# Conditioned GRU with residual: reset and candidate input projections merged into wider matmuls over a new PSUM bank layout, gates reordered, loop body unrolled to eight blocks

A Trainium2 kernel in raw Bass, reviewed for correctness before it was run.

## The reference

~~~python
import numpy as np
import jax
import jax.numpy as jnp
def _softmax(x, axis=-1):
    return jax.nn.softmax(x, axis=axis)
def _gelu(x):
    return jax.nn.gelu(x, approximate=True)
def _silu(x):
    return jax.nn.silu(x)
def _sigmoid(x):
    return jax.nn.sigmoid(x)
def _layernorm(x, axis=-1, eps=1e-05):
    m = jnp.mean(x, axis=axis, keepdims=True)
    v = jnp.var(x, axis=axis, keepdims=True)
    return (x - m) / jnp.sqrt(v + eps)
def _scatter_add(tgt, idx, src, axis=0):
    return tgt.at[idx].add(src)
def _segment_sum(src, seg, n):
    return jax.ops.segment_sum(src, seg, n)
kernel_name = 'mk_cond_resid_d1_seqx_r2_4bcdfd'
def setup_inputs(seed: int=0):
    np.random.seed(seed)
    _w = jnp.asarray
    def _rec_inputs():
        import jax
        import jax.numpy as jnp
        _rk = jax.random.key(seed)
        x = 4.136e-05 + 0.9999 * jax.random.normal(jax.random.fold_in(_rk, 1), (32, 512, 512), jnp.float32)
        _lenS = 512 - jax.random.randint(jax.random.fold_in(_rk, 7), (32,), 0, max(1, 512 // 4) + 1, jnp.int32)
        _lenS2 = 512 - jax.random.randint(jax.random.fold_in(_rk, 8), (32,), 0, max(1, 512 // 4) + 1, jnp.int32)
        cond_1024 = -0.00608245 + 1.00131 * jax.random.normal(jax.random.fold_in(_rk, 11), (32, 512), jnp.float32)
        return (x, cond_1024)
    x, cond_1024 = _rec_inputs()
    def _L0_cond_setup():
        import jax, jax.numpy as jnp
        import numpy as np
        B, T, D_IN, V_IN, E = (64, 128, 512, 512, 512)
        key = jax.random.key(seed)
        ks = jax.random.split(key, 16)
        s = 0.01
        return {'video': jax.random.normal(ks[0], (B, V_IN), jnp.float32), 'seq': jax.random.normal(ks[1], (B, T, D_IN), jnp.float32), 'W_z': jax.random.normal(ks[2], (D_IN, E), jnp.float32) * s, 'U_z': jax.random.normal(ks[3], (E, E), jnp.float32) * s, 'C_z': jax.random.normal(ks[4], (V_IN, E), jnp.float32) * s, 'b_z': jnp.zeros((E,), jnp.float32), 'W_r': jax.random.normal(ks[5], (D_IN, E), jnp.float32) * s, 'U_r': jax.random.normal(ks[6], (E, E), jnp.float32) * s, 'C_r': jax.random.normal(ks[7], (V_IN, E), jnp.float32) * s, 'b_r': jnp.zeros((E,), jnp.float32), 'W': jax.random.normal(ks[8], (D_IN, E), jnp.float32) * s, 'U': jax.random.normal(ks[9], (E, E), jnp.float32) * s, 'C': jax.random.normal(ks[10], (V_IN, E), jnp.float32) * s, 'b': jnp.zeros((E,), jnp.float32)}
    _L0_cond_all = _L0_cond_setup()
    _L0_cond_in = {k: v for k, v in _L0_cond_all.items() if k in ('W_z', 'U_z', 'C_z', 'b_z', 'W_r', 'U_r', 'C_r', 'b_r', 'W', 'U', 'C', 'b')}
    del _L0_cond_all
    return {'x': x, 'cond_1024': cond_1024, 'L0_cond_W_z': _L0_cond_in['W_z'], 'L0_cond_U_z': _L0_cond_in['U_z'], 'L0_cond_C_z': _L0_cond_in['C_z'], 'L0_cond_b_z': _L0_cond_in['b_z'], 'L0_cond_W_r': _L0_cond_in['W_r'], 'L0_cond_U_r': _L0_cond_in['U_r'], 'L0_cond_C_r': _L0_cond_in['C_r'], 'L0_cond_b_r': _L0_cond_in['b_r'], 'L0_cond_W': _L0_cond_in['W'], 'L0_cond_U': _L0_cond_in['U'], 'L0_cond_C': _L0_cond_in['C'], 'L0_cond_b': _L0_cond_in['b']}
def reference(x, cond_1024, L0_cond_W_z, L0_cond_U_z, L0_cond_C_z, L0_cond_b_z, L0_cond_W_r, L0_cond_U_r, L0_cond_C_r, L0_cond_b_r, L0_cond_W, L0_cond_U, L0_cond_C, L0_cond_b):
    import jax
    import jax.numpy as jnp
    def _L0_cond_ref(video, seq, W_z, U_z, C_z, b_z, W_r, U_r, C_r, b_r, W, U, C, b):
        import jax, jax.numpy as jnp
        import numpy as np
        B, T, D_IN, V_IN, E = (64, 128, 512, 512, 512)
        vz = video @ C_z + b_z
        vr = video @ C_r + b_r
        vh = video @ C + b
        xz = jnp.einsum('btd,de->bte', seq, W_z)
        xr = jnp.einsum('btd,de->bte', seq, W_r)
        xh = jnp.einsum('btd,de->bte', seq, W)
        def step(h, xs):
            xzt, xrt, xht = xs
            z = jax.nn.sigmoid(xzt + h @ U_z + vz)
            r = jax.nn.sigmoid(xrt + h @ U_r + vr)
            hh = jnp.tanh(xht + r * h @ U + vh)
            h_new = (1.0 - z) * h + z * hh
            return (h_new, h_new)
        h0 = jnp.zeros((seq.shape[0], U.shape[0]), seq.dtype)
        xs = (jnp.swapaxes(xz, 0, 1), jnp.swapaxes(xr, 0, 1), jnp.swapaxes(xh, 0, 1))
        _, out_t = jax.lax.scan(step, h0, xs)
        return jnp.swapaxes(out_t, 0, 1)
    x = x + _L0_cond_ref(cond_1024, x, L0_cond_W_z, L0_cond_U_z, L0_cond_C_z, L0_cond_b_z, L0_cond_W_r, L0_cond_U_r, L0_cond_C_r, L0_cond_b_r, L0_cond_W, L0_cond_U, L0_cond_C, L0_cond_b)
    return x
_drawn_inputs = setup_inputs
def setup_inputs(seed=0):
    import zlib
    import numpy as np
    out = dict(_drawn_inputs(seed))
    spreads = {'L0_cond_b_z': (0.0, 0.8), 'L0_cond_b_r': (0.0, 0.8), 'L0_cond_b': (0.0, 0.1)}
    factors = {'L0_cond_W_z': 3.823,
     'L0_cond_U_z': 8.0,
     'L0_cond_C_z': 4.656,
     'L0_cond_W_r': 8.0,
     'L0_cond_U_r': 8.0,
     'L0_cond_C_r': 8.0}
    for name, (base, spread) in spreads.items():
        noise = np.random.default_rng([zlib.crc32(name.encode()), seed]).standard_normal(out[name].shape)
        drawn = base * np.exp(spread * noise) if base else spread * noise
        out[name] = jnp.asarray(drawn.astype(out[name].dtype))
    for name, factor in factors.items():
        out[name] = (out[name] * factor).astype(out[name].dtype)
    return out
~~~

## The kernel before

This version passed the check below.

~~~python
import concourse.bass as bass
from concourse import mybir
from contextlib import ExitStack
def conditioned_gru_residual_kernel(nc, x, cond, W_z, U_z, C_z, b_z, W_r, U_r, C_r, b_r, W_h, U_h, C_h, b_h, out):
    f32, f16 = mybir.dt.float32, mybir.dt.float16
    ALU, ACT = mybir.AluOpType, mybir.ActivationFunctionType
    B, T, D = x.shape
    E = U_z.shape[1]
    P = 128
    J = P // B
    Q = P // B
    N = E // J
    G = 3
    R, Z, C = 0, 1, 2
    SET = 4
    BLOCK = 8
    BODY = 2
    STEPS = BLOCK * BODY
    PASSES = T // STEPS
    SLOTS = 4
    MULS = G * Q * J
    BEFORE_C = 6
    X_TURN = 2
    assert D == E and J * N == E and Q * B == N and T % STEPS == 0
    x_rows = x.rearrange("b (n t) (j e) -> n j b t e", t=BLOCK, j=J)
    out_rows = out.rearrange("b (n t) (j e) -> n j b t e", t=BLOCK, j=J)
    ctx = ExitStack()
    with ctx:
        def sb(name, shape, dt=f32):
            return ctx.enter_context(nc.sbuf_tensor(name, shape, dt))
        def sem(name):
            return ctx.enter_context(nc.semaphore(name))
        def pair(name):
            return [sem(f"{name}{j}") for j in range(2)]
        u = sb("u", [P, G, Q, E])
        w = sb("w", [P, G, Q, E])
        c_w = sb("c_w", [P, G, Q, E])
        x_nat = [sb(f"x_nat{n}", [P, BLOCK, N]) for n in range(BODY)]
        result = [sb(f"result{n}", [P, BLOCK, N]) for n in range(BODY)]
        x_t = [sb(f"x_t{k}", [P, SET, N]) for k in range(2)]
        state = sb("state", [P, SLOTS, N])
        h_t = sb("h_t", [P, N])
        reset = sb("reset", [P, N])
        reset_t = sb("reset_t", [P, N])
        gate_r, gate_z, gate_c = sb("gate_r", [P, N]), sb("gate_z", [P, N]), sb("gate_c", [P, N])
        keep, kept, taken = sb("keep", [P, N]), sb("kept", [P, N]), sb("taken", [P, N])
        cond_nat = sb("cond_nat", [P, N])
        cond_t = sb("cond_t", [P, N])
        bias = sb("bias", [P, G, N])
        base = sb("base", [P, G, N])
        zeros = sb("zeros", [P, SET * N], f16)
        banks = [[ctx.enter_context(nc.psum_tensor(f"bank_{k}_{'rzc'[g]}", [P, SET * N], f32)) for g in range(G)]
                 for k in range(2)]
        s_state_zero, s_zeros = sem("s_state_zero"), sem("s_zeros")
        s_cond_in, s_bias_in = sem("s_cond_in"), sem("s_bias_in")
        s_c_in, s_w_in, s_u_in = ([sem(f"{n}{g}") for g in range(G)] for n in ("s_c_in", "s_w_in", "s_u_in"))
        s_cond_t, s_base_mm, s_base, s_bits = sem("s_cond_t"), sem("s_base_mm"), sem("s_base"), sem("s_bits")
        x_in, result_out = pair("x_in"), pair("result_out")
        x_t_ready = sem("x_t_ready")
        seeded = [sem(f"seeded{g}") for g in range(G)]
        r_mm, z_mm, c_mm = sem("r_mm"), sem("z_mm"), sem("c_mm")
        r_gate, z_keep, z_gate, c_gate = sem("r_gate"), sem("z_keep"), sem("z_gate"), sem("c_gate")
        reset_ready, reset_t_ready = sem("reset_ready"), sem("reset_t_ready")
        kept_ready, taken_ready = sem("kept_ready"), sem("taken_ready")
        h_ready, h_t_ready, out_ready = sem("h_ready"), sem("h_t_ready"), sem("out_ready")
        def part(j):
            return slice(B * j, B * (j + 1))
        def cols(c):
            return slice(N * c, N * (c + 1))
        block = ctx.enter_context(nc.Block())
        @block.sync
        def _(sp):
            def load_x(n, j):
                for p in range(J):
                    sp.dma_start(x_nat[j][part(p)], x_rows[n, p]).then_inc(x_in[j], 16)
            def load_weights(tile, source, done):
                rows = source.rearrange("(j q s) e -> j s q e", j=J, q=Q)
                for p in range(J):
                    sp.dma_start(tile[part(p)], rows[p]).then_inc(done, 16)
            for p in range(J):
                sp.dma_start(cond_nat[part(p)], cond[:, cols(p)]).then_inc(s_cond_in, 16)
            for g, b in enumerate((b_r, b_z, b_h)):
                for p in range(J):
                    sp.dma_start(bias[part(p), g], b[cols(p)].unsqueeze(0).to_broadcast([B, N])).then_inc(s_bias_in, 16)
            for j in range(BODY):
                load_x(j, j)
            for g, c in enumerate((C_r, C_z, C_h)):
                load_weights(c_w[:, g], c, s_c_in[g])
            for g, m in enumerate((W_r, W_z, W_h)):
                load_weights(w[:, g], m, s_w_in[g])
            for g, m in enumerate((U_r, U_z, U_h)):
                load_weights(u[:, g], m, s_u_in[g])
            def block_of_steps(i, j, last):
                n = i * BODY + j
                sp.wait_ge(out_ready, BLOCK * (n + 1) if last else sp.snap(BLOCK * n + BLOCK))
                if not last:
                    load_x(n + BODY, j)
                for p in range(J):
                    sp.dma_start(out_rows[n, p], result[j][part(p)]).then_inc(result_out[j], 16)
            with sp.Fori(0, PASSES - 1) as i:
                for j in range(BODY):
                    block_of_steps(i, j, False)
            for j in range(BODY):
                block_of_steps(PASSES - 1, j, True)
            for j in range(BODY):
                sp.wait_ge(result_out[j], 16 * J * PASSES)
        @block.gpsimd
        def _(pool):
            nc.gpsimd.memset(state[:], 0.0).then_inc(s_state_zero, 1)
            nc.gpsimd.memset(h_t[:], 0.0).then_inc(s_state_zero, 1)
            nc.gpsimd.memset(zeros[:], 0.0).then_inc(s_zeros, 1)
            pool.wait_ge(s_state_zero, 2)
            pool.sem_inc(h_t_ready, 1)
            def step(i, tt, last):
                s = i * STEPS + tt
                j, t = divmod(tt, BLOCK)
                now = s + 1 if last else pool.snap(s + 1)
                pool.wait_ge(z_keep, now)
                nc.gpsimd.tensor_tensor(kept[:], keep[:], state[:, (tt - 1) % SLOTS], ALU.mult).then_inc(kept_ready, 1)
                if t == 0 and (not isinstance(i, int) or i > 0):
                    pool.wait_ge(result_out[j], 16 * J * i)
                pool.wait_ge(h_ready, now)
                nc.gpsimd.tensor_tensor(result[j][:, t], x_nat[j][:, t], state[:, tt % SLOTS], ALU.add)\
                    .then_inc(out_ready, 1)
            for tt in range(STEPS):
                step(0, tt, True)
            with pool.Fori(1, PASSES - 1) as i:
                for tt in range(STEPS):
                    step(i, tt, False)
            for tt in range(STEPS):
                step(PASSES - 1, tt, True)
        @block.tensor
        def _(pe):
            def product(bank, c, turned, weights, first=False):
                for q in range(Q):
                    for j in range(J):
                        last = nc.tensor.matmul(bank[part(j), cols(c)], turned[:, part(q)], weights[:, q, cols(j)],
                                                start=first and q == 0, stop=q == Q - 1, skip_group_check=True)
                return last
            def project(k, c, f0, f1, sets):
                for f in range(f0, f1):
                    g, f = divmod(f, Q * J)
                    q, j = divmod(f, J)
                    if q == 0 and j == 0 and c == 0:
                        pe.wait_ge(seeded[g], sets)
                        if g == 0:
                            pe.wait_ge(x_t_ready, sets)
                    nc.tensor.matmul(banks[k][g][part(j), cols(c)], x_t[k][:, c, part(q)], w[:, g, q, cols(j)],
                                     start=False, stop=True, skip_group_check=True)
            pe.wait_ge(s_cond_t, 1)
            for g in range(G):
                pe.wait_ge(s_c_in[g], 16 * J)
                product(banks[1][g], 0, cond_t, c_w[:, g], first=True).then_inc(s_base_mm, 1)
            pe.wait_ge(s_zeros, 1)
            pe.wait_ge(s_base, G)
            for k in range(2):
                for g in range(G):
                    nc.tensor.matmul(banks[k][g][:], zeros[:, 0:P], zeros[:], start=True, stop=True).then_inc(s_bits, 1)
            for g in range(G):
                pe.wait_ge(s_w_in[g], 16 * J)
            for c in range(SET):
                project(0, c, 0, MULS, 1)
            for g in range(G):
                pe.wait_ge(s_u_in[g], 16 * J)
            def step(i, tt, last):
                s = i * STEPS + tt
                k, c = divmod(tt, SET)
                here, there = banks[k % 2], (k + 1) % 2
                now = s + 1 if last else pe.snap(s + 1)
                sets = (s - c) // SET + 2 if last else pe.snap(i * (STEPS // SET) + k + 2)
                fill = not (last and tt >= STEPS - SET)
                pe.wait_ge(h_t_ready, now)
                product(here[R], c, h_t, u[:, R]).then_inc(r_mm, 1)
                product(here[Z], c, h_t, u[:, Z]).then_inc(z_mm, 1)
                if fill:
                    project(there, c, 0, BEFORE_C, sets)
                pe.wait_ge(reset_t_ready, now)
                product(here[C], c, reset_t, u[:, C]).then_inc(c_mm, 1)
                if fill:
                    project(there, c, BEFORE_C, MULS, sets)
            with pe.Fori(0, PASSES - 1) as i:
                for tt in range(STEPS):
                    step(i, tt, False)
            for tt in range(STEPS):
                step(PASSES - 1, tt, True)
        @block.scalar
        def _(act):
            def seed(k, g):
                nc.scalar.activation(banks[k][g][:].rearrange("p (c n) -> p c n", c=SET),
                                     base[:, g].unsqueeze(1).to_broadcast([P, SET, N]), ACT.Copy)\
                    .then_inc(seeded[g], 1)
            act.wait_ge(s_bits, 2 * G)
            act.wait_ge(s_base, G)
            for k in range(2):
                for g in range(G):
                    seed(k, g)
            def step(i, tt, last):
                s = i * STEPS + tt
                k, c = divmod(tt, SET)
                here = banks[k % 2]
                now = s + 1 if last else act.snap(s + 1)
                act.wait_ge(r_mm, now)
                nc.scalar.activation(gate_r[:], here[R][:, cols(c)], ACT.Sigmoid).then_inc(r_gate, 1)
                act.wait_ge(z_mm, now)
                nc.scalar.activation(keep[:], here[Z][:, cols(c)], ACT.Sigmoid, scale=-1.0).then_inc(z_keep, 1)
                nc.scalar.activation(gate_z[:], here[Z][:, cols(c)], ACT.Sigmoid).then_inc(z_gate, 1)
                reseed = c == SET - 1 and not (last and tt >= STEPS - 2 * SET)
                if reseed:
                    act.wait_ge(r_gate, now)
                    seed(k % 2, R)
                act.wait_ge(c_mm, now)
                nc.scalar.activation(gate_c[:], here[C][:, cols(c)], ACT.Tanh).then_inc(c_gate, 1)
                if reseed:
                    act.wait_ge(z_gate, now)
                    seed(k % 2, Z)
                    act.wait_ge(c_gate, now)
                    seed(k % 2, C)
            with act.Fori(0, PASSES - 1) as i:
                for tt in range(STEPS):
                    step(i, tt, False)
            for tt in range(STEPS):
                step(PASSES - 1, tt, True)
        @block.vector
        def _(dve):
            V = nc.vector
            dve.wait_ge(s_cond_in, 16 * J)
            V.transpose(cond_t[:], cond_nat[:]).then_inc(s_cond_t, 1)
            def turn_x(k, j, half):
                V.transpose(x_t[k][:].rearrange("p c n -> p (c n)"),
                            x_nat[j][:, half * SET:(half + 1) * SET].rearrange("p c n -> p (c n)"))\
                    .then_inc(x_t_ready, 1)
            dve.wait_ge(x_in[0], 16 * J)
            turn_x(0, 0, 0)
            turn_x(1, 0, 1)
            dve.wait_ge(s_bias_in, 16 * J * G)
            for g in range(G):
                dve.wait_ge(s_base_mm, g + 1)
                V.tensor_tensor(base[:, g], banks[1][g][:, cols(0)], bias[:, g], ALU.add).then_inc(s_base, 1)
            def step(i, tt, last):
                s = i * STEPS + tt
                k, c = divmod(tt, SET)
                now = s + 1 if last else dve.snap(s + 1)
                old, new = state[:, (tt - 1) % SLOTS], state[:, tt % SLOTS]
                dve.wait_ge(r_gate, now)
                V.tensor_tensor(reset[:], gate_r[:], old, ALU.mult).then_inc(reset_ready, 1)
                dve.wait_ge(reset_ready, now)
                V.transpose(reset_t[:], reset[:]).then_inc(reset_t_ready, 1)
                if c == X_TURN and not (last and tt >= STEPS - 2 * SET):
                    m = k + 2
                    j = (m // 2) % BODY
                    if m % 2 == 0:
                        dve.wait_ge(x_in[j], 16 * J * (i + (2 if m >= STEPS // SET else 1)))
                    turn_x(m % 2, j, m % 2)
                dve.wait_ge(c_gate, now)
                V.tensor_tensor(taken[:], gate_c[:], gate_z[:], ALU.mult).then_inc(taken_ready, 1)
                dve.wait_ge(kept_ready, now)
                dve.wait_ge(taken_ready, now)
                V.tensor_tensor(new, taken[:], kept[:], ALU.add).then_inc(h_ready, 1)
                dve.wait_ge(h_ready, now)
                V.transpose(h_t[:], new).then_inc(h_t_ready, 1)
            with dve.Fori(0, PASSES - 1) as i:
                for tt in range(STEPS):
                    step(i, tt, False)
            for tt in range(STEPS):
                step(PASSES - 1, tt, True)
_INS = ["x", "cond_1024", "L0_cond_W_z", "L0_cond_U_z", "L0_cond_C_z", "L0_cond_b_z", "L0_cond_W_r", "L0_cond_U_r",
        "L0_cond_C_r", "L0_cond_b_r", "L0_cond_W", "L0_cond_U", "L0_cond_C", "L0_cond_b"]
def kernel(**inputs):
    import numpy as _np
    import concourse.bacc as _bacc
    from concourse import mybir as _mybir
    from concourse.bass_utils import run_bass_kernel_spmd as _run
    nc = _bacc.Bacc("TRN2", target_bir_lowering=False, num_devices=1)
    arrays, args = {}, []
    for name in _INS:
        a = _np.ascontiguousarray(inputs[name])
        arrays[f"in_{name}_dram"] = a
        args.append(nc.dram_tensor(f"in_{name}_dram", a.shape, _mybir.dt.from_np(a.dtype), kind="ExternalInput").ap())
    shape = inputs["x"].shape
    args.append(nc.dram_tensor("out_dram", shape, _mybir.dt.float32, kind="ExternalOutput").ap())
    conditioned_gru_residual_kernel(nc, *args)
    r = _run(nc, [arrays], core_ids=[0])
    return r.results[0]["out_dram"]
~~~

## The change

The reset and candidate gates become neighbours (`R, C, Z = 0, 1, 2`), so that one 256-column matmul projects x for both and the projection count per step falls from 48 to 32. Their accumulators share four PSUM banks, each holding two time steps, while the update gate keeps one bank per set of four steps. The first reset/candidate bank of a set is reseeded at the third step, which moves work off the end of the set. The dynamic loop body grows from 16 to 64 steps while x and the results stay double-buffered, so fewer back edges are paid.

~~~diff
--- before.py
+++ after.py
@@ -10,17 +10,19 @@
     J = P // B
     Q = P // B
     N = E // J
     G = 3
-    R, Z, C = 0, 1, 2
+    R, C, Z = 0, 1, 2
+    RC = slice(R, C + 1)
     SET = 4
     BLOCK = 8
-    BODY = 2
+    BODY = 8
+    BUFS = 2
     STEPS = BLOCK * BODY
     PASSES = T // STEPS
     SLOTS = 4
-    MULS = G * Q * J
-    BEFORE_C = 6
+    MULS = 2 * Q * J
+    BEFORE_C = 5
     X_TURN = 2
     assert D == E and J * N == E and Q * B == N and T % STEPS == 0
     x_rows = x.rearrange("b (n t) (j e) -> n j b t e", t=BLOCK, j=J)
     out_rows = out.rearrange("b (n t) (j e) -> n j b t e", t=BLOCK, j=J)
@@ -34,10 +36,10 @@
             return [sem(f"{name}{j}") for j in range(2)]
         u = sb("u", [P, G, Q, E])
         w = sb("w", [P, G, Q, E])
         c_w = sb("c_w", [P, G, Q, E])
-        x_nat = [sb(f"x_nat{n}", [P, BLOCK, N]) for n in range(BODY)]
-        result = [sb(f"result{n}", [P, BLOCK, N]) for n in range(BODY)]
+        x_nat = [sb(f"x_nat{n}", [P, BLOCK, N]) for n in range(BUFS)]
+        result = [sb(f"result{n}", [P, BLOCK, N]) for n in range(BUFS)]
         x_t = [sb(f"x_t{k}", [P, SET, N]) for k in range(2)]
         state = sb("state", [P, SLOTS, N])
         h_t = sb("h_t", [P, N])
         reset = sb("reset", [P, N])
@@ -48,17 +50,20 @@
         cond_t = sb("cond_t", [P, N])
         bias = sb("bias", [P, G, N])
         base = sb("base", [P, G, N])
         zeros = sb("zeros", [P, SET * N], f16)
-        banks = [[ctx.enter_context(nc.psum_tensor(f"bank_{k}_{'rzc'[g]}", [P, SET * N], f32)) for g in range(G)]
-                 for k in range(2)]
+        rc_bank = [[ctx.enter_context(nc.psum_tensor(f"rc_bank{k}{h}", [P, 2, 2, N], f32)) for h in range(2)]
+                   for k in range(2)]
+        z_bank = [ctx.enter_context(nc.psum_tensor(f"z_bank{k}", [P, SET, N], f32)) for k in range(2)]
+        def cell(k, g, c):
+            return z_bank[k][:, c] if g == Z else rc_bank[k][c // 2][:, c % 2, g]
         s_state_zero, s_zeros = sem("s_state_zero"), sem("s_zeros")
         s_cond_in, s_bias_in = sem("s_cond_in"), sem("s_bias_in")
         s_c_in, s_w_in, s_u_in = ([sem(f"{n}{g}") for g in range(G)] for n in ("s_c_in", "s_w_in", "s_u_in"))
         s_cond_t, s_base_mm, s_base, s_bits = sem("s_cond_t"), sem("s_base_mm"), sem("s_base"), sem("s_bits")
         x_in, result_out = pair("x_in"), pair("result_out")
         x_t_ready = sem("x_t_ready")
-        seeded = [sem(f"seeded{g}") for g in range(G)]
+        rc_seeded, z_seeded = sem("rc_seeded"), sem("z_seeded")
         r_mm, z_mm, c_mm = sem("r_mm"), sem("z_mm"), sem("c_mm")
         r_gate, z_keep, z_gate, c_gate = sem("r_gate"), sem("z_keep"), sem("z_gate"), sem("c_gate")
         reset_ready, reset_t_ready = sem("reset_ready"), sem("reset_t_ready")
         kept_ready, taken_ready = sem("kept_ready"), sem("taken_ready")
@@ -78,85 +83,91 @@
                 for p in range(J):
                     sp.dma_start(tile[part(p)], rows[p]).then_inc(done, 16)
             for p in range(J):
                 sp.dma_start(cond_nat[part(p)], cond[:, cols(p)]).then_inc(s_cond_in, 16)
-            for g, b in enumerate((b_r, b_z, b_h)):
+            for g, b in enumerate((b_r, b_h, b_z)):
                 for p in range(J):
                     sp.dma_start(bias[part(p), g], b[cols(p)].unsqueeze(0).to_broadcast([B, N])).then_inc(s_bias_in, 16)
-            for j in range(BODY):
-                load_x(j, j)
-            for g, c in enumerate((C_r, C_z, C_h)):
+            for n in range(BUFS):
+                load_x(n, n)
+            for g, c in enumerate((C_r, C_h, C_z)):
                 load_weights(c_w[:, g], c, s_c_in[g])
-            for g, m in enumerate((W_r, W_z, W_h)):
+            for g, m in enumerate((W_r, W_h, W_z)):
                 load_weights(w[:, g], m, s_w_in[g])
-            for g, m in enumerate((U_r, U_z, U_h)):
+            for g, m in enumerate((U_r, U_h, U_z)):
                 load_weights(u[:, g], m, s_u_in[g])
             def block_of_steps(i, j, last):
                 n = i * BODY + j
                 sp.wait_ge(out_ready, BLOCK * (n + 1) if last else sp.snap(BLOCK * n + BLOCK))
-                if not last:
-                    load_x(n + BODY, j)
-                for p in range(J):
-                    sp.dma_start(out_rows[n, p], result[j][part(p)]).then_inc(result_out[j], 16)
+                if not (last and j >= BODY - BUFS):
+                    load_x(n + BUFS, j % BUFS)
+                for p in range(J):
+                    sp.dma_start(out_rows[n, p], result[j % BUFS][part(p)]).then_inc(result_out[j % BUFS], 16)
             with sp.Fori(0, PASSES - 1) as i:
                 for j in range(BODY):
                     block_of_steps(i, j, False)
             for j in range(BODY):
                 block_of_steps(PASSES - 1, j, True)
-            for j in range(BODY):
-                sp.wait_ge(result_out[j], 16 * J * PASSES)
+            for n in range(BUFS):
+                sp.wait_ge(result_out[n], 16 * J * (T // BLOCK // BUFS))
         @block.gpsimd
         def _(pool):
             nc.gpsimd.memset(state[:], 0.0).then_inc(s_state_zero, 1)
             nc.gpsimd.memset(h_t[:], 0.0).then_inc(s_state_zero, 1)
             nc.gpsimd.memset(zeros[:], 0.0).then_inc(s_zeros, 1)
             pool.wait_ge(s_state_zero, 2)
             pool.sem_inc(h_t_ready, 1)
-            def step(i, tt, last):
+            def step(i, tt, first, last):
                 s = i * STEPS + tt
                 j, t = divmod(tt, BLOCK)
-                now = s + 1 if last else pool.snap(s + 1)
+                now = s + 1 if first or last else pool.snap(s + 1)
                 pool.wait_ge(z_keep, now)
                 nc.gpsimd.tensor_tensor(kept[:], keep[:], state[:, (tt - 1) % SLOTS], ALU.mult).then_inc(kept_ready, 1)
-                if t == 0 and (not isinstance(i, int) or i > 0):
-                    pool.wait_ge(result_out[j], 16 * J * i)
+                n = j % BUFS
+                if t == 0 and (j >= BUFS or not first):
+                    pool.wait_ge(result_out[n], 16 * J * (i * (BODY // BUFS) + j // BUFS))
                 pool.wait_ge(h_ready, now)
-                nc.gpsimd.tensor_tensor(result[j][:, t], x_nat[j][:, t], state[:, tt % SLOTS], ALU.add)\
+                nc.gpsimd.tensor_tensor(result[n][:, t], x_nat[n][:, t], state[:, tt % SLOTS], ALU.add)\
                     .then_inc(out_ready, 1)
             for tt in range(STEPS):
-                step(0, tt, True)
+                step(0, tt, True, False)
             with pool.Fori(1, PASSES - 1) as i:
                 for tt in range(STEPS):
-                    step(i, tt, False)
-            for tt in range(STEPS):
-                step(PASSES - 1, tt, True)
+                    step(i, tt, False, False)
+            for tt in range(STEPS):
+                step(PASSES - 1, tt, False, True)
         @block.tensor
         def _(pe):
-            def product(bank, c, turned, weights, first=False):
+            def product(out, turned, weights, first=False):
                 for q in range(Q):
                     for j in range(J):
-                        last = nc.tensor.matmul(bank[part(j), cols(c)], turned[:, part(q)], weights[:, q, cols(j)],
+                        last = nc.tensor.matmul(out[part(j)], turned[:, part(q)], weights[:, q, cols(j)],
                                                 start=first and q == 0, stop=q == Q - 1, skip_group_check=True)
                 return last
             def project(k, c, f0, f1, sets):
                 for f in range(f0, f1):
-                    g, f = divmod(f, Q * J)
-                    q, j = divmod(f, J)
+                    q, j = divmod(f % (Q * J), J)
+                    rc = f < Q * J
                     if q == 0 and j == 0 and c == 0:
-                        pe.wait_ge(seeded[g], sets)
-                        if g == 0:
+                        pe.wait_ge(rc_seeded if rc else z_seeded, 2 * sets if rc else sets)
+                        if rc:
                             pe.wait_ge(x_t_ready, sets)
-                    nc.tensor.matmul(banks[k][g][part(j), cols(c)], x_t[k][:, c, part(q)], w[:, g, q, cols(j)],
-                                     start=False, stop=True, skip_group_check=True)
+                    turned = x_t[k][:, c, part(q)]
+                    if rc:
+                        nc.tensor.matmul(rc_bank[k][c // 2][part(j), c % 2], turned, w[:, RC, q, cols(j)],
+                                         start=False, stop=True, skip_group_check=True)
+                    else:
+                        nc.tensor.matmul(z_bank[k][part(j), c], turned, w[:, Z, q, cols(j)],
+                                         start=False, stop=True, skip_group_check=True)
             pe.wait_ge(s_cond_t, 1)
             for g in range(G):
                 pe.wait_ge(s_c_in[g], 16 * J)
-                product(banks[1][g], 0, cond_t, c_w[:, g], first=True).then_inc(s_base_mm, 1)
+                product(z_bank[1][:, g], cond_t, c_w[:, g], first=g == 0).then_inc(s_base_mm, 1)
             pe.wait_ge(s_zeros, 1)
             pe.wait_ge(s_base, G)
             for k in range(2):
-                for g in range(G):
-                    nc.tensor.matmul(banks[k][g][:], zeros[:, 0:P], zeros[:], start=True, stop=True).then_inc(s_bits, 1)
+                for bank in (*rc_bank[k], z_bank[k]):
+                    nc.tensor.matmul(bank[:], zeros[:, 0:P], zeros[:], start=True, stop=True).then_inc(s_bits, 1)
             for g in range(G):
                 pe.wait_ge(s_w_in[g], 16 * J)
             for c in range(SET):
                 project(0, c, 0, MULS, 1)
@@ -164,19 +175,19 @@
                 pe.wait_ge(s_u_in[g], 16 * J)
             def step(i, tt, last):
                 s = i * STEPS + tt
                 k, c = divmod(tt, SET)
-                here, there = banks[k % 2], (k + 1) % 2
+                here, there = k % 2, (k + 1) % 2
                 now = s + 1 if last else pe.snap(s + 1)
                 sets = (s - c) // SET + 2 if last else pe.snap(i * (STEPS // SET) + k + 2)
                 fill = not (last and tt >= STEPS - SET)
                 pe.wait_ge(h_t_ready, now)
-                product(here[R], c, h_t, u[:, R]).then_inc(r_mm, 1)
-                product(here[Z], c, h_t, u[:, Z]).then_inc(z_mm, 1)
+                product(cell(here, R, c), h_t, u[:, R]).then_inc(r_mm, 1)
+                product(cell(here, Z, c), h_t, u[:, Z]).then_inc(z_mm, 1)
                 if fill:
                     project(there, c, 0, BEFORE_C, sets)
                 pe.wait_ge(reset_t_ready, now)
-                product(here[C], c, reset_t, u[:, C]).then_inc(c_mm, 1)
+                product(cell(here, C, c), reset_t, u[:, C]).then_inc(c_mm, 1)
                 if fill:
                     project(there, c, BEFORE_C, MULS, sets)
             with pe.Fori(0, PASSES - 1) as i:
                 for tt in range(STEPS):
@@ -184,38 +195,41 @@
             for tt in range(STEPS):
                 step(PASSES - 1, tt, True)
         @block.scalar
         def _(act):
-            def seed(k, g):
-                nc.scalar.activation(banks[k][g][:].rearrange("p (c n) -> p c n", c=SET),
-                                     base[:, g].unsqueeze(1).to_broadcast([P, SET, N]), ACT.Copy)\
-                    .then_inc(seeded[g], 1)
+            def seed_rc(k, h):
+                nc.scalar.activation(rc_bank[k][h][:], base[:, RC].unsqueeze(1).to_broadcast([P, 2, 2, N]), ACT.Copy)\
+                    .then_inc(rc_seeded, 1)
+            def seed_z(k):
+                nc.scalar.activation(z_bank[k][:], base[:, Z].unsqueeze(1).to_broadcast([P, SET, N]), ACT.Copy)\
+                    .then_inc(z_seeded, 1)
             act.wait_ge(s_bits, 2 * G)
             act.wait_ge(s_base, G)
             for k in range(2):
-                for g in range(G):
-                    seed(k, g)
+                seed_rc(k, 0)
+                seed_rc(k, 1)
+                seed_z(k)
             def step(i, tt, last):
                 s = i * STEPS + tt
                 k, c = divmod(tt, SET)
-                here = banks[k % 2]
+                here = k % 2
+                reseed = not (last and tt >= STEPS - 2 * SET + c)
                 now = s + 1 if last else act.snap(s + 1)
                 act.wait_ge(r_mm, now)
-                nc.scalar.activation(gate_r[:], here[R][:, cols(c)], ACT.Sigmoid).then_inc(r_gate, 1)
+                nc.scalar.activation(gate_r[:], cell(here, R, c), ACT.Sigmoid).then_inc(r_gate, 1)
                 act.wait_ge(z_mm, now)
-                nc.scalar.activation(keep[:], here[Z][:, cols(c)], ACT.Sigmoid, scale=-1.0).then_inc(z_keep, 1)
-                nc.scalar.activation(gate_z[:], here[Z][:, cols(c)], ACT.Sigmoid).then_inc(z_gate, 1)
-                reseed = c == SET - 1 and not (last and tt >= STEPS - 2 * SET)
-                if reseed:
-                    act.wait_ge(r_gate, now)
-                    seed(k % 2, R)
+                nc.scalar.activation(keep[:], cell(here, Z, c), ACT.Sigmoid, scale=-1.0).then_inc(z_keep, 1)
+                nc.scalar.activation(gate_z[:], cell(here, Z, c), ACT.Sigmoid).then_inc(z_gate, 1)
+                if reseed and c == 2:
+                    act.wait_ge(c_gate, now - 1)
+                    seed_rc(here, 0)
                 act.wait_ge(c_mm, now)
-                nc.scalar.activation(gate_c[:], here[C][:, cols(c)], ACT.Tanh).then_inc(c_gate, 1)
-                if reseed:
+                nc.scalar.activation(gate_c[:], cell(here, C, c), ACT.Tanh).then_inc(c_gate, 1)
+                if reseed and c == SET - 1:
                     act.wait_ge(z_gate, now)
-                    seed(k % 2, Z)
+                    seed_z(here)
                     act.wait_ge(c_gate, now)
-                    seed(k % 2, C)
+                    seed_rc(here, 1)
             with act.Fori(0, PASSES - 1) as i:
                 for tt in range(STEPS):
                     step(i, tt, False)
             for tt in range(STEPS):
@@ -234,9 +248,9 @@
             turn_x(1, 0, 1)
             dve.wait_ge(s_bias_in, 16 * J * G)
             for g in range(G):
                 dve.wait_ge(s_base_mm, g + 1)
-                V.tensor_tensor(base[:, g], banks[1][g][:, cols(0)], bias[:, g], ALU.add).then_inc(s_base, 1)
+                V.tensor_tensor(base[:, g], z_bank[1][:, g], bias[:, g], ALU.add).then_inc(s_base, 1)
             def step(i, tt, last):
                 s = i * STEPS + tt
                 k, c = divmod(tt, SET)
                 now = s + 1 if last else dve.snap(s + 1)
@@ -246,12 +260,12 @@
                 dve.wait_ge(reset_ready, now)
                 V.transpose(reset_t[:], reset[:]).then_inc(reset_t_ready, 1)
                 if c == X_TURN and not (last and tt >= STEPS - 2 * SET):
                     m = k + 2
-                    j = (m // 2) % BODY
+                    n = m // 2
                     if m % 2 == 0:
-                        dve.wait_ge(x_in[j], 16 * J * (i + (2 if m >= STEPS // SET else 1)))
-                    turn_x(m % 2, j, m % 2)
+                        dve.wait_ge(x_in[n % BUFS], 16 * J * (i * (BODY // BUFS) + n // BUFS + 1))
+                    turn_x(m % 2, n % BUFS, m % 2)
                 dve.wait_ge(c_gate, now)
                 V.tensor_tensor(taken[:], gate_c[:], gate_z[:], ALU.mult).then_inc(taken_ready, 1)
                 dve.wait_ge(kept_ready, now)
                 dve.wait_ge(taken_ready, now)
~~~

## The check

The check is the build for the chip, then a run in the instruction-level simulator with its race detector on. The run must end, and the outputs must be finite and agree with the reference within bounds. The ways it can end:

A. it passes
B. a data race: two accesses to the same memory (SBUF, PSUM or DRAM) that nothing orders, a PSUM bank conflict among them
C. a semaphore race: a wait that different increments can meet, or an increment or clear that is not ordered with a wait and can change what the wait sees
D. deadlock or hang: instructions wait on each other for ever, whether the build finds the cycle, the simulator stops, or the run times out
E. NaN or inf turns up in an output or on the way
F. wrong values: finite, but they differ from the reference by more than the check allows
G. a read of memory that was never written or still holds another tile's data, or an access out of bounds
H. the build refuses the kernel: no space, an operand or instruction that the hardware rules do not allow, or a check of the builder such as low-precision accumulation
I. the chip stops the program with an error

## The review, before the run

Sizes are B=32, J=Q=4, N=128, STEPS=64, PASSES=8. Six PSUM tensors of 2 KiB each fill six of the eight banks.

**x and result buffers.** Global block `i*8+j` uses buffer `j%2`, and 8 is even, so parity holds across trips.
- The DVE wait `16 * J * (i * (BODY // BUFS) + n // BUFS + 1)` is right. At k=14, n=8 it gives 64*(4i+5), the first load of the next pass into buffer 0.
- The last pass stops loading at j=6, so block 63 is the last one loaded.
- Pool waits for 64*(4i + j//2), which covers every earlier store of that buffer. The final wait is 64*32 = 2048, which matches. Safe.

**Seed counts.** The start-up seeds leave `rc_seeded`=4 and `z_seeded`=2. Each set adds two and one. PE in set S waits for 2(S+2) and S+2, which are met only after set S-1 has reseeded. `tt >= STEPS - 2 * SET + c` reduces to k>=14, so sets 14 and 15 of the last pass skip reseeding and nothing starves. Safe.

**Steady-state banks.**
- ACT reads the R cell, and PE later writes the C cell of the same bank. That write waits on `reset_t_ready`, which follows `r_gate`.
- The next step's R and Z writes follow `h_t_ready`, which depends on `c_gate` and `kept_ready`.
- `seed_rc(here, 0)` at c==2 follows `act.wait_ge(c_gate, now - 1)`. PE is then in `rc_bank[here][1]`, `z_bank[here]` or the other set.
- `seed_z` and `seed_rc(here, 1)` wait on their own reads. Safe.

**Written bits.** The zero matmuls set all bits in six banks, and `s_bits` reaches 6 = `2 * G`. After that, every matmul uses start=False onto ACT seeds. In the conditioning products only g=0 starts. Its start clears the whole bank in each quadrant, so the first matmul of g=1 and g=2 overwrites. The arithmetic is right.

**Layout.** Biases and all three weight families are loaded as r, h, z. `w[:, RC, q, cols(j)]` is [128,2,128] against output [32,2,128]. The seed broadcast [P,2,2,N] matches the cell order. Numerics are unchanged.

**Builder.** `matmul(bank[:], zeros[:, 0:P], zeros[:])` now has a multi-dimensional output and a flat 512-column operand with equal element counts. The longer body makes 128 `snap` calls on PE. Both are small risks.

**Start-up conditioning products: least trust.** The three products formerly went to three banks, `banks[1][g]`. They now go to three column ranges of one bank:

`product(z_bank[1][:, g], cond_t, c_w[:, g], first=g == 0).then_inc(s_base_mm, 1)`

DVE drains each one as soon as it is done:

`dve.wait_ge(s_base_mm, g + 1)` followed by `V.tensor_tensor(base[:, g], z_bank[1][:, g], bias[:, g], ALU.add)`

Between product g and product g+1, PE waits only for `s_c_in[g + 1]`, a weight DMA. PE's first wait on DVE's drains is `pe.wait_ge(s_base, G)`, after all three products. So DVE's read of columns 0..127 is unordered with PE's writes to columns 128..255 of the same bank, and likewise for the next pair.

The columns are disjoint, but DVE reads all four quadrants and PE writes all four. The Trainium skill, "PSUM — Partial Sum Buffer", says two engines in one bank and quadrant at once collide even at different columns, and that the hardware does not arbitrate. Overlap is also plausible in time. Product 0 is 16 fp32 matmuls, and the next weights may land meanwhile. The same event that releases DVE then finds PE free to start product 1.

The earlier version kept PE and its readers ordered on every bank. Here a wait on `s_base >= g` before product g, or a single drain after all three, would restore that order. No line supplies it. A detector that compares only byte ranges would see no conflict, and that is the main path to a pass.

Chances: A 0.27, B 0.57, C 0.02, D 0.02, E 0.01, F 0.03, G 0.02, H 0.06, I 0.00.

Forecast: B.

## The result

The version failed with a data race.

~~~text
PsumBankConflict: PSUM bank conflict (core 0): PE WRITE(z_bank1) and the earlier DVE READ(z_bank1) both use PSUM bank 5, partitions 0-31, and nothing orders them: the earlier instruction is DVE instruction #4 and engine PE is only synchronized with DVE instructions through #1. Two engines may not access one 2048-byte PSUM bank within the same 32-partition quadrant at the same time, reads included and whether or not their bytes overlap (here partitions 0-127 on DVE and 0-31 on PE): the bank is one single-ported RAM per partition and the hardware does not arbitrate. On trn2 the NEFF runs to completion and NRT reports TRAINIUM_NC_ERROR_TYPE_PSUM_COLLISION (NRT_EXEC_COMPLETED_WITH_ERR, code 1004), a colliding read can return corrupted data and a colliding Activation or DVE write is mostly dropped; measured for every pairing of a PE write, an Activation read or write and a DVE read or write in one block, clean across quadrants and across banks. Order the two with a semaphore wait, or put them on different banks. (neuron-cc's scheduler fences such pairs, in a pass concourse does not run; Tile serializes the accesses to each PSUM bank.)
Prior Instruction I-13514 : DVE TensorTensor wait:S[s_base_mm]>=1 out=[dt.float32@base_set:[[384, 128], [1, 128]]] in=[dt.float32@z_bank1_set:[[512, 128], [1, 128]], dt.float32@bias_set:[[384, 128], [1, 128]]] op=AluOpType.add  update:S[s_base]++1
Current Instruction I-1440 :  PE Matmult wait:S[s_c_in1]>=64 out=[dt.float32@z_bank1_set+128:[[512, 32], [1, 128]]] in=[dt.float32@c_w_set+2048:[[6144, 128], [1, 128]], dt.float32@cond_t_set:[[128, 128], [1, 32]]] start_tensor_calc=False stop_tensor_calc=False tile_size=(128, 32) tile_position=(0, 0) 
~~~

## The repair

A later version passed the same check. Against the failing version:

~~~diff
--- before.py
+++ after.py
@@ -54,6 +54,7 @@
         rc_bank = [[ctx.enter_context(nc.psum_tensor(f"rc_bank{k}{h}", [P, 2, 2, N], f32)) for h in range(2)]
                    for k in range(2)]
         z_bank = [ctx.enter_context(nc.psum_tensor(f"z_bank{k}", [P, SET, N], f32)) for k in range(2)]
+        base_cell = [rc_bank[1][0][:, 0, 0], rc_bank[1][1][:, 0, 0], z_bank[1][:, 0]]
         def cell(k, g, c):
             return z_bank[k][:, c] if g == Z else rc_bank[k][c // 2][:, c % 2, g]
         s_state_zero, s_zeros = sem("s_state_zero"), sem("s_zeros")
@@ -161,7 +162,7 @@
             pe.wait_ge(s_cond_t, 1)
             for g in range(G):
                 pe.wait_ge(s_c_in[g], 16 * J)
-                product(z_bank[1][:, g], cond_t, c_w[:, g], first=g == 0).then_inc(s_base_mm, 1)
+                product(base_cell[g], cond_t, c_w[:, g], first=True).then_inc(s_base_mm, 1)
             pe.wait_ge(s_zeros, 1)
             pe.wait_ge(s_base, G)
             for k in range(2):
@@ -220,7 +221,7 @@
                 nc.scalar.activation(keep[:], cell(here, Z, c), ACT.Sigmoid, scale=-1.0).then_inc(z_keep, 1)
                 nc.scalar.activation(gate_z[:], cell(here, Z, c), ACT.Sigmoid).then_inc(z_gate, 1)
                 if reseed and c == 2:
-                    act.wait_ge(c_gate, now - 1)
+                    act.wait_ge(c_gate, s if last else act.snap(s))
                     seed_rc(here, 0)
                 act.wait_ge(c_mm, now)
                 nc.scalar.activation(gate_c[:], cell(here, C, c), ACT.Tanh).then_inc(c_gate, 1)
@@ -249,7 +250,7 @@
             dve.wait_ge(s_bias_in, 16 * J * G)
             for g in range(G):
                 dve.wait_ge(s_base_mm, g + 1)
-                V.tensor_tensor(base[:, g], z_bank[1][:, g], bias[:, g], ALU.add).then_inc(s_base, 1)
+                V.tensor_tensor(base[:, g], base_cell[g], bias[:, g], ALU.add).then_inc(s_base, 1)
             def step(i, tt, last):
                 s = i * STEPS + tt
                 k, c = divmod(tt, SET)
~~~

## Which parts matter

Each of these was run through the same check:

- only the part of the repair at lines 57 to 57 (from `def cell(k, g, c):`) of the failing version: failed with a data race, as before
- only the part of the repair at lines 223 to 223 (from `act.wait_ge(c_gate, now - 1)`) of the failing version: failed with a data race, as before
- the repair without its part at lines 164 to 164 (from `product(z_bank[1][:, g], cond_t, c_w[:, g], first=g == 0).then_inc(s_b`) of the failing version: read memory that it had not written, or went out of bounds ("RuntimeError: Attempt to read data for psum tensor rc_bank10 (id: 3) accessed memory that's uninitialized")
- the repair without its part at lines 223 to 223 (from `act.wait_ge(c_gate, now - 1)`) of the failing version: passed the check
- the repair without its part at lines 252 to 252 (from `V.tensor_tensor(base[:, g], z_bank[1][:, g], bias[:, g], ALU.add).then`) of the failing version: read memory that it had not written, or went out of bounds ("RuntimeError: Attempt to read data for psum tensor z_bank1 (id: 6) accessed memory that's uninitialized")

## Why

**The fault.** The change sends all three conditioning products into one PSUM bank:

`product(z_bank[1][:, g], cond_t, c_w[:, g], first=g == 0).then_inc(s_base_mm, 1)`

DVE empties each column range as soon as its product is announced:

`dve.wait_ge(s_base_mm, g + 1)`, then `V.tensor_tensor(base[:, g], z_bank[1][:, g], bias[:, g], ALU.add).then_inc(s_base, 1)`

Before product g+1, PE waits only for `pe.wait_ge(s_c_in[g], 16 * J)` of its own trip, which is a weight load. PE's first wait on DVE's drains is `pe.wait_ge(s_base, G)`, after all three products. In the version before, each product had its own bank, `banks[1][g]`, so reading one while writing the next was harmless.

**How the message arises.** DVE's first three instructions are the transpose into `cond_t` and the two `turn_x` calls. The fourth is the g=0 add, which matches "DVE instruction #4" with `wait:S[s_base_mm]>=1`.

PE has waited on DVE only through `pe.wait_ge(s_cond_t, 1)`, the first of the four, hence "only synchronized with DVE instructions through #1".

The PE instruction waits for `S[s_c_in1]>=64`. It writes `z_bank1_set+128`, takes its weights from `c_w_set+2048` (Q*E = 4*512, so g=1), and sits at tile position (0, 0). It is therefore the first matmul of product g=1. It writes columns 128..255 on partitions 0-31, while DVE reads columns 0..127 on all 128 partitions. The bytes are disjoint, but bank and quadrant are shared and nothing orders the two.

**What the repair does.** `base_cell` gives the products three banks again: `rc_bank[1][0]`, `rc_bank[1][1]` and `z_bank[1]`. PE writes `base_cell[g]` and DVE reads the same cell. Draining one product now touches a different bank from the one PE fills next. The first reuse of any of these banks is by the zero matmuls, which already stand behind `pe.wait_ge(s_base, G)`. This removes the conflict itself and does not merely quiet the report.

**What the part runs show.**
- The definition of `base_cell` alone still races, because nothing uses it yet.
- Leaving out the PE edit at line 164 makes DVE read `rc_bank10` before any write, since the products still go to `z_bank1`.
- Leaving out the DVE edit at line 252 gives an uninitialised read of `z_bank1`, because products 0 and 1 have moved elsewhere.
- The edit at line 223, which replaces `now - 1` with `s if last else act.snap(s)`, has no part in it. Alone it fails as before, and the repair without it passes.

The definition and the two edits that use it therefore belong together.

The move from `first=g == 0` to `first=True` goes with the new banks. With a shared bank, the starts of product 0, one matmul per quadrant, cleared the written bits for all three column ranges. With three banks, each needs its own start. No run separates this from the rest of line 164.

**Not settled.** The message names only the pair g=0 drain and g=1 product. The g=1 drain and g=2 product have the same form, but no run reported them. The message shows missing order, not that the two accesses overlapped in time. Keeping the shared bank and making PE wait for `s_base` to reach g before product g should also order each pair; not run.

## On a chip

It can do harm on a chip if DVE's drain and PE's next product meet in time. The Trainium skill page "PSUM — Partial Sum Buffer" reports that a TensorE write and a VectorE read in one bank and quadrant raise `PSUM_COLLISION` even at disjoint columns, with status 1004 and mostly wrong data for the reader. A wrong value in `base` would then be seeded into every step, but nothing shown measures this kernel on a chip.

## The review in hindsight

The review was right in letter, place and mechanism. The deciding step was to list what PE waits for between two products. It found that "Between product g and product g+1, PE waits only for `s_c_in[g + 1]`, a weight DMA", and that the first wait on `s_base` comes after all three. It then judged the access by bank and quadrant instead of by columns, and compared it with the three separate banks of the earlier version.

It also kept two questions apart that are easily merged. The written-bit arithmetic of `first=g == 0` was found sound, and that was not taken as proof that the sharing was safe.

The main doubt that held the forecast at 0.57 was that a detector might compare only byte ranges. The tool's message says that overlap of bytes does not matter. The zero matmuls with multi-dimensional outputs and the longer body, listed as small builder risks, remain in the repaired version, which passed.

## What to carry to other kernels

When a change packs results from several PSUM banks into one, list every engine that reads or writes that bank and check what orders each pair by bank and quadrant, not by columns. Sound written bits and disjoint columns do not settle this. Include the start-up code: a producer that runs ahead of its consumer may do no harm while each result has its own bank, but once results share a bank and quadrant, something must order the consumer's reads and the producer's later writes.
